# Row-pooling stage reworked: softmax weights from one exponential and fp32 pooling matmuls that read x1 directly, with the matching buffers, waits and vector-engine column steps

A Trainium2 kernel in raw Bass, reviewed for correctness before it was run.

## The reference

~~~python
import numpy as np
import jax
import jax.numpy as jnp
def _softmax(x, axis=-1):
    return jax.nn.softmax(x, axis=axis)
def _gelu(x):
    return jax.nn.gelu(x, approximate=True)
def _silu(x):
    return jax.nn.silu(x)
def _sigmoid(x):
    return jax.nn.sigmoid(x)
def _layernorm(x, axis=-1, eps=1e-05):
    m = jnp.mean(x, axis=axis, keepdims=True)
    v = jnp.var(x, axis=axis, keepdims=True)
    return (x - m) / jnp.sqrt(v + eps)
def _scatter_add(tgt, idx, src, axis=0):
    return tgt.at[idx].add(src)
def _segment_sum(src, seg, n):
    return jax.ops.segment_sum(src, seg, n)
kernel_name = 'mk_cond_resid_d2_seqx_r4_1a945f'
def setup_inputs(seed: int=0):
    np.random.seed(seed)
    _w = jnp.asarray
    def _rec_inputs():
        import jax
        import jax.numpy as jnp
        _rk = jax.random.key(seed)
        x = -7.109e-05 + 0.9999 * jax.random.normal(jax.random.fold_in(_rk, 1), (32, 256, 256), jnp.float32)
        _lenS = 256 - jax.random.randint(jax.random.fold_in(_rk, 7), (32,), 0, max(1, 256 // 4) + 1, jnp.int32)
        _lenS2 = 256 - jax.random.randint(jax.random.fold_in(_rk, 8), (32,), 0, max(1, 256 // 4) + 1, jnp.int32)
        itok_B_0_3 = jax.random.randint(jax.random.fold_in(_rk, 11), (32,), 0, 4, jnp.int32)
        itok_B_0_2 = jax.random.randint(jax.random.fold_in(_rk, 12), (32,), 0, 3, jnp.int32)
        return (x, itok_B_0_3, itok_B_0_2)
    x, itok_B_0_3, itok_B_0_2 = _rec_inputs()
    def _L0_cond_setup():
        import jax, jax.numpy as jnp
        import numpy as np
        D = 256
        RANK = 16
        ALPHA = 16.0
        SCALING = ALPHA / RANK
        N_LANG = 4
        B, S = (32, 512)
        key = jax.random.key(seed)
        k1, k2, k3, k4, k5 = jax.random.split(key, 5)
        x = jax.random.normal(k1, (B, S, D), dtype=jnp.float32)
        language_ids = jax.random.randint(k2, (B,), 0, N_LANG, dtype=jnp.int32)
        lora_A = jax.random.normal(k3, (N_LANG, RANK, D), dtype=jnp.float32) * 0.02
        lora_B = jax.random.normal(k4, (N_LANG, D, RANK), dtype=jnp.float32) * 0.02
        lang_embed = jax.random.normal(k5, (N_LANG, D), dtype=jnp.float32) * 0.02
        return {'x': x, 'language_ids': language_ids, 'lora_A': lora_A, 'lora_B': lora_B, 'lang_embed': lang_embed}
    _L0_cond_all = _L0_cond_setup()
    _L0_cond_in = {k: v for k, v in _L0_cond_all.items() if k in ('lora_A', 'lora_B', 'lang_embed')}
    del _L0_cond_all
    def _L1_cond_setup():
        import jax, jax.numpy as jnp
        import numpy as np
        NEG_INF = -1e+30
        key = jax.random.key(seed)
        k1, k2, k3, k4, k5 = jax.random.split(key, 5)
        B, S, D, A = (16, 256, 256, 64)
        hidden = jax.random.normal(k1, (B, S, D), dtype=jnp.float32)
        W1 = jax.random.normal(k2, (D, A), dtype=jnp.float32) / np.sqrt(D)
        b1 = jax.random.normal(k3, (A,), dtype=jnp.float32) * 0.01
        v = jax.random.normal(k4, (A,), dtype=jnp.float32) / np.sqrt(A)
        prompt_type_ids = jax.random.randint(k5, (B,), 0, 3, dtype=jnp.int32)
        return {'hidden': hidden, 'W1': W1, 'b1': b1, 'v': v, 'prompt_type_ids': prompt_type_ids}
    _L1_cond_all = _L1_cond_setup()
    _L1_cond_in = {k: v for k, v in _L1_cond_all.items() if k in ('W1', 'b1', 'v')}
    del _L1_cond_all
    return {'x': x, 'itok_B_0_3': itok_B_0_3, 'itok_B_0_2': itok_B_0_2, 'L0_cond_lora_A': _L0_cond_in['lora_A'], 'L0_cond_lora_B': _L0_cond_in['lora_B'], 'L0_cond_lang_embed': _L0_cond_in['lang_embed'], 'L1_cond_W1': _L1_cond_in['W1'], 'L1_cond_b1': _L1_cond_in['b1'], 'L1_cond_v': _L1_cond_in['v']}
def reference(x, itok_B_0_3, itok_B_0_2, L0_cond_lora_A, L0_cond_lora_B, L0_cond_lang_embed, L1_cond_W1, L1_cond_b1, L1_cond_v):
    import jax
    import jax.numpy as jnp
    def _L0_cond_ref(x, language_ids, lora_A, lora_B, lang_embed):
        import jax, jax.numpy as jnp
        import numpy as np
        D = 256
        RANK = 16
        ALPHA = 16.0
        SCALING = ALPHA / RANK
        N_LANG = 4
        B, S = (32, 512)
        A = lora_A[language_ids]
        Bm = lora_B[language_ids]
        emb = lang_embed[language_ids]
        t = jnp.einsum('bsd,brd->bsr', x, A)
        lora_out = jnp.einsum('bsr,bdr->bsd', t, Bm) * SCALING
        return lora_out + emb[:, None, :]
    def _L1_cond_ref(hidden, W1, b1, v, prompt_type_ids):
        import jax, jax.numpy as jnp
        import numpy as np
        NEG_INF = -1e+30
        B, S, D = hidden.shape
        attn_in = jnp.tanh(jnp.einsum('bsd,da->bsa', hidden, W1) + b1)
        scores = jnp.einsum('bsa,a->bs', attn_in, v)
        idx = jnp.arange(S)
        j = idx[:, None]
        l = idx[None, :]
        prefix_m = l <= j
        postfix_m = l >= j
        cloze_m = l != j
        pt = prompt_type_ids[:, None, None]
        mask = jnp.where(pt == 0, prefix_m[None], jnp.where(pt == 1, postfix_m[None], cloze_m[None]))
        masked_scores = jnp.where(mask, scores[:, None, :], NEG_INF)
        p = jax.nn.softmax(masked_scores, axis=-1)
        cnt = jnp.sum(mask, axis=-1).astype(hidden.dtype)
        pooled = jnp.einsum('bjl,bld->bjd', p, hidden) / cnt[..., None]
        return pooled
    x = x + _L0_cond_ref(x, itok_B_0_3, L0_cond_lora_A, L0_cond_lora_B, L0_cond_lang_embed)
    x = x + _L1_cond_ref(x, L1_cond_W1, L1_cond_b1, L1_cond_v, itok_B_0_2)
    return x
_drawn_inputs = setup_inputs
def setup_inputs(seed=0):
    import zlib
    import numpy as np
    out = dict(_drawn_inputs(seed))
    spreads = {}
    factors = {'L0_cond_lang_embed': 2.87, 'L1_cond_W1': 4.349, 'L1_cond_b1': 8.0, 'L1_cond_v': 4.502}
    for name, (base, spread) in spreads.items():
        noise = np.random.default_rng([zlib.crc32(name.encode()), seed]).standard_normal(out[name].shape)
        drawn = base * np.exp(spread * noise) if base else spread * noise
        out[name] = jnp.asarray(drawn.astype(out[name].dtype))
    for name, factor in factors.items():
        out[name] = (out[name] * factor).astype(out[name].dtype)
    return out
~~~

## The kernel before

This version passed the check below.

~~~python
import concourse.bass as bass
from concourse import mybir
from contextlib import ExitStack
def lora_prompt_pool_kernel(
    nc: bass.Bass,
    x: bass.AP,
    prompt_type: bass.AP,
    language: bass.AP,
    lora_A: bass.AP,
    lora_B: bass.AP,
    lang_embed: bass.AP,
    W1: bass.AP,
    b1: bass.AP,
    v: bass.AP,
    out: bass.AP,
):
    fp32 = mybir.dt.float32
    bf16 = mybir.dt.bfloat16
    f32r = mybir.dt.float32r
    i32 = mybir.dt.int32
    ALU = mybir.AluOpType
    ACT = mybir.ActivationFunctionType
    B, S, D = x.shape
    L, R, _ = lora_A.shape
    A = W1.shape[1]
    P = 128
    NS = S // P
    ND = D // P
    NT = 3
    U = 8
    V = 4
    T0 = A
    REP = 3
    TL = T0 + (REP - 1) * R
    M = T0 + REP * R
    K = M + 2
    DZ = D + 2
    NEG = -1e30
    BIG = 1e38
    LOG2E = 1.4426950408889634
    ROUND = 12582912.0
    LN2_HI = 0.693359375
    LN2_LO = -2.12194440e-4
    LN2 = 0.6931471805599453
    NUDGE = 6e-5
    x_v = x.rearrange("b (c p) d -> b p c d", p=P)
    out_v = out.rearrange("b (c p) d -> b p c d", p=P)
    ctx = ExitStack()
    with ctx:
        def sb(name, shape, dt=fp32):
            return ctx.enter_context(nc.sbuf_tensor(name, shape, dt))
        def sem(name):
            return ctx.enter_context(nc.semaphore(name))
        x_in = sb("x_in", [P, U, NS, D])
        x1 = sb("x1", [P, B, NS, DZ])
        xT = sb("xT", [P, 2, ND, S])
        tanh = sb("tanh", [2 * A, V, S])
        tT = sb("tT", [P, V, S], f32r)
        q = sb("q", [P, V, NS, S], f32r)
        yh = sb("yh", [P, V, NS, DZ], f32r)
        yl = sb("yl", [P, V, NS, DZ], f32r)
        o = sb("o", [P, V, NS, D])
        wall = sb("wall", [P, L, ND, M])
        wallB = sb("wallB", [P, L, D])
        wsel = sb("wsel", [P, V, ND, M])
        wselB = sb("wselB", [P, V, D], f32r)
        mask = sb("mask", [P, NT, NS, S], bf16)
        pick = sb("pick", [P, B, P], bf16)
        picked = sb("picked", [P, B])
        ident = sb("ident", [P, P])
        identb = sb("identb", [P, P], bf16)
        ones = sb("ones", [P, P])
        spare = sb("spare", [P, 1])
        lAn = sb("lAn", [L * R, D])
        lB = sb("lB", [P, L * ND, R])
        lBx = sb("lBx", [P, L * ND, P])
        hB = sb("hB", [P, L * D], f32r)
        rB = sb("rB", [P, L * D])
        w1 = sb("w1", [P, ND, A])
        own = sb("own", [L * R, L])
        G = sb("G", [L * R, L, A])
        b1r = sb("b1r", [1, A])
        v_sb = sb("v_sb", [2 * A, 1])
        v_hot = sb("v_hot", [2 * A, B // 2, B])
        v_row = sb("v_row", [2 * A, V, B])
        emb = sb("emb", [L, D])
        embT = sb("embT", [P, ND * L])
        biasL = sb("biasL", [L, A])
        bias = sb("bias", [A, B])
        ids_i = sb("ids_i", [P, 2, B], i32)
        ids = sb("ids", [P, 2, B])
        lang_hot = sb("lang_hot", [L, B])
        part = sb("part", [P, 1])
        low = sb("low", [P, 1])
        sign = sb("sign", [P, 1])
        cnt_t = sb("cnt_t", [P, NT, NS])
        cnt = sb("cnt", [P, B, NS])
        hot = sb("hot", [P, NT, B])
        type_i = sb("type_i", [B, 1], i32)
        type_r = sb("type_r", [B, 1])
        hot_r = sb("hot_r", [B, NT])
        cap = sb("cap", [B, NT])
        s_row = sb("s_row", [B, S])
        s_col = sb("s_col", [P, NS, B])
        n_col = sb("n_col", [P, NS, B])
        f_col = sb("f_col", [P, NS, B])
        g_col = sb("g_col", [P, NS, B])
        q_bias = sb("q_bias", [P, NS, B])
        n_row = sb("n_row", [B, S])
        pre = sb("pre", [B, S + 1])
        suf = sb("suf", [B, S + 1])
        m = sb("m", [B, 2, S])
        parts = sb("parts", [P, S], bf16)
        zc = sb("zc", [P, 2, NS])
        rz = sb("rz", [P, 2, NS])
        psum = ctx.enter_context(nc.psum_tensor("psum", [P, 8, 512], fp32))
        bank = [psum[:, i, :] for i in range(8)]
        xT_ps = [bank[0], bank[1]]
        proj_ps = [bank[2], bank[3]]
        lora_ps = [bank[4], bank[5]]
        score_ps = bank[6]
        work_ps = bank[7]
        arg_ps = [bank[0], bank[1]]
        pool_ps = [psum[:, 2:4, :], psum[:, 6:8, :]]
        core_loaded = sem("core_loaded")
        v_loaded = sem("v_loaded")
        more_loaded = sem("more_loaded")
        ident_ready = sem("ident_ready")
        consts = sem("consts")
        pick_ready = sem("pick_ready")
        mask_ready = sem("mask_ready")
        link_d = sem("link_d")
        small_T = sem("small_T")
        G_ready = sem("G_ready")
        folded = sem("folded")
        lBx_ready = sem("lBx_ready")
        B_T = sem("B_T")
        wall_ready = sem("wall_ready")
        rB_ready = sem("rB_ready")
        hB_ready = sem("hB_ready")
        wallB_ready = sem("wallB_ready")
        bias_L = sem("bias_L")
        bias_ready = sem("bias_ready")
        x_loaded = [sem(f"x_loaded{u}") for u in range(U)]
        transposed = sem("transposed")
        xT_ready = sem("xT_ready")
        w_selected = sem("w_selected")
        v_selected = sem("v_selected")
        b_selected = sem("b_selected")
        projected = sem("projected")
        tanh_ready = sem("tanh_ready")
        th_ready = sem("th_ready")
        t_ready = sem("t_ready")
        lora_done = sem("lora_done")
        scored = sem("scored")
        x1_ready = sem("x1_ready")
        s_row_ready = sem("s_row_ready")
        s_col_done = sem("s_col_done")
        link_row = sem("link_row")
        link_col = sem("link_col")
        f_ready = sem("f_ready")
        g_ready = sem("g_ready")
        max_ready = sem("max_ready")
        arg_ready = sem("arg_ready")
        q_ready = sem("q_ready")
        yh_ready = sem("yh_ready")
        yl_ready = sem("yl_ready")
        pooled = sem("pooled")
        z_ready = sem("z_ready")
        r_ready = sem("r_ready")
        o_ready = [sem(f"o_ready{j}") for j in range(NS)]
        stored = [sem(f"stored{k}") for k in range(V)]
        N_CORE, N_MORE = 5, 4
        block = ctx.enter_context(nc.Block())
        def exists(i, u):
            return not isinstance(i, int) or 0 <= i + u < B
        def reused(i, u, slots):
            return not isinstance(i, int) or i + u >= slots
        def of(t, i, u):
            if isinstance(i, int) or u < 0:
                return t[:, bass.ds(i + u, 1)]
            return t[:, u:][:, bass.ds(i, 1)]
        def over(eng, body):
            for u in range(U):
                body(0, u)
            with eng.Fori(U, B - 2 * U + 1, U) as i:
                for u in range(U):
                    body(i, u)
            for u in range(U):
                body(B - U, u)
        @block.sync
        def _(sp):
            for dst, src in (
                (lB[:, 0:L, :], lora_B[:, 0:P, :].rearrange("l p r -> p l r")),
                (lB[:, L:2 * L, :], lora_B[:, P:2 * P, :].rearrange("l p r -> p l r")),
                (w1[:], W1.rearrange("(c p) a -> p c a", p=P)),
            ):
                sp.dma_start(dst, src).then_inc(core_loaded, 16)
            for k, src in enumerate((language, prompt_type)):
                sp.dma_start(ids_i[:, k, :], src.rearrange("(a n) -> a n", a=1).to_broadcast([P, B])).then_inc(more_loaded, 16)
            def load(i, u):
                b = i + u
                if reused(i, u, U):
                    sp.wait_ge(x1_ready, b - U + 1)
                sp.dma_start(x_in[:, u % U, :, :], x_v[bass.ds(b, 1), :, :, :].rearrange("b p c d -> (b p) c d")
                             ).then_inc(x_loaded[u % U], 16)
            over(sp, load)
            def store(i, u):
                b = i + u
                if isinstance(i, int) and b == B - 1:
                    for j in range(NS):
                        sp.wait_ge(o_ready[j], B)
                        sp.dma_start(out[b, j * P:(j + 1) * P, :], o[:, u % V, j, :]).then_inc(stored[u % V], 16)
                    return
                sp.wait_ge(o_ready[NS - 1], b + 1)
                sp.dma_start(out_v[bass.ds(b, 1), :, :, :].rearrange("b p c d -> (b p) c d"), o[:, u % V, :, :]
                             ).then_inc(stored[u % V], 16)
            over(sp, store)
            for k in range(V):
                sp.wait_ge(stored[k], 16 * (B // V + (k == V - 1)))
        @block.gpsimd
        def _(pool):
            nc.gpsimd.memset(ones[:], 1.0).then_inc(consts, 1)
            pool.wait_ge(consts, 1)
            for dst in (ident, identb):
                nc.gpsimd.affine_select(out=dst[:], in_=ones[:], compare_op=ALU.is_equal, fill=0.0, base=0,
                                        pattern=[[-1, P]], channel_multiplier=1).then_inc(ident_ready, 1)
            nc.gpsimd.affine_select(out=own[:], in_=ones[0:L * R, 0:L], compare_op=ALU.is_ge, fill=0.0, base=0,
                                    pattern=[[-R, L]], channel_multiplier=1).then_inc(consts, 1)
            pool.wait_ge(consts, 2)
            nc.gpsimd.affine_select(out=own[:], in_=own[:], compare_op=ALU.is_ge, fill=0.0, base=R - 1,
                                    pattern=[[R, L]], channel_multiplier=-1).then_inc(ident_ready, 1)
            nc.gpsimd.iota(part[:], pattern=[[0, 1]], base=0, channel_multiplier=1,
                           allow_small_or_imprecise_dtypes=True)
            nc.gpsimd.memset(low[:], 0.0)
            nc.gpsimd.memset(mask[:], 0.0)
            nc.gpsimd.memset(parts[:], 0.0).then_inc(consts, 1)
            pool.wait_ge(consts, 3)
            nc.gpsimd.affine_select(out=low[:], in_=low[:], compare_op=ALU.not_equal, fill=1.0, base=-(K - 1),
                                    pattern=[[0, 1]], channel_multiplier=1).then_inc(consts, 1)
            pool.wait_ge(consts, 4)
            nc.gpsimd.affine_select(out=sign[:], in_=ones[:, 0:1], compare_op=ALU.is_ge, fill=0.0, base=-(T0 + R),
                                    pattern=[[0, 1]], channel_multiplier=1).then_inc(consts, 1)
            pool.wait_ge(consts, 5)
            nc.gpsimd.affine_select(out=sign[:], in_=sign[:], compare_op=ALU.is_ge, fill=0.0, base=T0 + 2 * R - 1,
                                    pattern=[[0, 1]], channel_multiplier=-1).then_inc(consts, 1)
            pool.wait_ge(consts, 6)
            nc.gpsimd.tensor_tensor(low[:], low[:], sign[:], ALU.add).then_inc(consts, 1)
            pool.wait_ge(consts, 7)
            nc.gpsimd.tensor_scalar(sign[:], low[:], -2.0, 1.0, ALU.mult, ALU.add).then_inc(consts, 1)
            pool.wait_ge(v_loaded, 16 * 2)
            for h in range(2):
                if h == 1:
                    pool.wait_ge(consts, 9)
                nc.gpsimd.affine_select(out=v_hot[h * A:(h + 1) * A, :, :],
                                        in_=v_sb[h * A:(h + 1) * A, :].rearrange("p (a c) -> p a c", a=1).to_broadcast([A, B // 2, B]),
                                        compare_op=ALU.is_equal, fill=0.0, base=h, pattern=[[2, B // 2], [-1, B]],
                                        channel_multiplier=0).then_inc(consts, 1)
            pool.wait_ge(consts, 10)
            for c in range(NS):
                for t, base, step in ((0, c * P + 1, 1), (1, S - c * P, -1), (2, S - 1, 0)):
                    nc.gpsimd.iota(cnt_t[:, t, c:c + 1], pattern=[[0, 1]], base=base, channel_multiplier=step,
                                   allow_small_or_imprecise_dtypes=True)
            nc.gpsimd.memset(x1[:, :, :, D:DZ], 1.0).then_inc(consts, 1)
            pool.wait_ge(consts, NCONST)
            def mask_part(n):
                c, t = n // NT, n % NT
                compare, base, step = ((ALU.is_ge, -c * P, 1), (ALU.is_ge, c * P, -1), (ALU.not_equal, c * P, -1))[t]
                nc.gpsimd.affine_select(out=mask[:, t, c, :], in_=mask[:, t, c, :], compare_op=compare, fill=NEG,
                                        base=base, pattern=[[step, S]], channel_multiplier=-step).then_inc(mask_ready, 1)
            def select(i, u):
                b = i + u
                lang = pool.value_load(of(ids_i[0:1, 0, :], i, u), min_val=0, max_val=L - 1)
                if isinstance(i, int) and b == 0:
                    pool.wait_ge(wall_ready, 3)
                if reused(i, u, V):
                    pool.wait_ge(projected, b - V + 1)
                nc.gpsimd.tensor_copy(wsel[:, u % V, :, :], wall[:, bass.ds(lang, 1), :, :].rearrange("p a c n -> p (a c) n")
                                      ).then_inc(w_selected, 1)
                if u % 2 == 0:
                    if reused(i, u, 2 * V):
                        pool.wait_ge(scored, b - 2 * V + 2)
                    pool.wait_ge(w_selected, b + 1)
                    nc.gpsimd.tensor_copy(v_row[:, u // 2 % V, :], v_hot[:].rearrange("p k n -> p (k n)")[:, bass.ds(b * (B // 2), B)]
                                          ).then_inc(v_selected, 2)
                if isinstance(i, int) and i == 0 and u < NT * NS:
                    mask_part(u)
            pool.wait_ge(more_loaded, 16 * N_MORE)
            over(pool, select)
        @block.tensor
        def _(pe):
            def transpose(i, u):
                b = i + u
                pe.wait_ge(x_loaded[u % U], i * (16 // U) + 16 * (u // U + 1))
                if reused(i, u, 2):
                    pe.wait_ge(xT_ready, b - 1)
                for c in range(ND):
                    for s in range(NS):
                        last = nc.tensor.transpose(xT_ps[u % 2][:, c * S + s * P:c * S + (s + 1) * P],
                                                   x_in[:, u % U, s, c * P:(c + 1) * P], ident[:])
                last.then_inc(transposed, 1)
            def project(i, u):
                b = i + u
                pe.wait_ge(xT_ready, b + 1)
                pe.wait_ge(w_selected, b + 1)
                if reused(i, u, 2):
                    pe.wait_ge(tanh_ready, b - 1)
                    pe.wait_ge(t_ready, b - 1)
                for c in range(ND):
                    last = nc.tensor.matmul(proj_ps[u % 2][0:M, 0:S], wsel[:, u % V, c, :],
                                            xT[:, u % 2, c, :], start=(c == 0), stop=(c == ND - 1))
                last.then_inc(projected, 1)
            def expand(i, u):
                b = i + u
                pe.wait_ge(t_ready, b + 1)
                pe.wait_ge(b_selected, b + 1)
                if reused(i, u, 2):
                    pe.wait_ge(x1_ready, b - 1)
                for s in range(NS):
                    last = nc.tensor.matmul(lora_ps[u % 2][:, s * D:(s + 1) * D], tT[T0:K, u % V, s * P:(s + 1) * P],
                                            wselB[T0:K, u % V, :], start=True, stop=True)
                last.then_inc(lora_done, 1)
            def score(i, u):
                b = i + u
                pe.wait_ge(tanh_ready, b + 1)
                pe.wait_ge(v_selected, b + 1)
                first, final = (isinstance(i, int) and i + u == n for n in (1, B - 1))
                nc.tensor.matmul(score_ps[0:B, 0:S], v_row[:, u // 2 % V, :], tanh[:, u // 2 % V, :],
                                 start=first, stop=final).then_inc(scored, 2)
            def keep_warm(n):
                for _ in range(n):
                    nc.tensor.matmul(bank[6][:, 0:P], ident[:], ones[:], start=True, stop=True)
            W = work_ps
            pe.wait_ge(ident_ready, 1)
            keep_warm(9)
            pe.wait_ge(core_loaded, 16 * N_CORE)
            pe.wait_ge(ident_ready, 3)
            for c in range(ND):
                nc.tensor.matmul(W[0:L * R, 192:192 + A], lB[:, c * L:(c + 1) * L, :].rearrange("p l r -> p (l r)"), w1[:, c, :],
                                 start=(c == 0), stop=(c == ND - 1))
            for c in range(ND):
                nc.tensor.transpose(bank[1][:, 64 * c:64 * c + L * R], lAn[:, c * P:(c + 1) * P], ident[0:L * R, 0:L * R])
                last = nc.tensor.transpose(W[:, 128 + L * c:128 + L * (c + 1)], emb[:, c * P:(c + 1) * P], ident[0:L, 0:L])
            last.then_inc(small_T, 1)
            keep_warm(2)
            pe.wait_ge(G_ready, 1)
            for c in range(ND):
                nc.tensor.matmul(bank[2 + c][:, 0:L * A], lAn[:, c * P:(c + 1) * P],
                                 G[:].rearrange("k l a -> k (l a)"), start=True, stop=True).then_inc(folded, 1)
            transpose(0, 0)
            pe.wait_ge(more_loaded, 16 * N_MORE)
            pe.wait_ge(lBx_ready, 1)
            for c in range(ND):
                nc.tensor.matmul(bank[6][0:L, B:B + A], embT[:, c * L:(c + 1) * L], w1[:, c, :], start=(c == 0), stop=False)
            nc.tensor.matmul(bank[6][0:L, B:B + A], ones[0:1, 0:L], b1r[:], start=False, stop=True).then_inc(bias_L, 1)
            for l in range(L):
                for c in range(ND):
                    last = nc.tensor.transpose(bank[4 + l // 2][:, (l % 2) * D + c * P:(l % 2) * D + (c + 1) * P],
                                               lBx[:, c * L + l, :], ident[:])
            last.then_inc(B_T, 1)
            pe.wait_ge(bias_L, 2)
            nc.tensor.matmul(bank[6][0:A, 0:B], biasL[:], lang_hot[:], start=True, stop=True).then_inc(bias_L, 1)
            pe.wait_ge(wall_ready, 3)
            def step(i, u):
                if exists(i, u + 1):
                    transpose(i, u + 1)
                project(i, u)
                if exists(i, u - 2):
                    expand(i, u - 2)
                    if u % 2 == 1:
                        score(i, u - 2)
            over(pe, step)
            score(B - U, U - 1)
            expand(B - U, U - 2)
            pe.wait_ge(s_row_ready, 1)
            for s in range(NS):
                last = nc.tensor.transpose(work_ps[:, s * B:(s + 1) * B], s_row[:, s * P:(s + 1) * P], ident[0:B, 0:B])
            last.then_inc(s_col_done, 1)
            keep_warm(16)
            pe.wait_ge(mask_ready, NT * NS)
            pe.wait_ge(pick_ready, U)
            def argument(i, u):
                b = i + u
                kind = pe.value_load(of(ids_i[0:1, 1, :], i, u), min_val=0, max_val=NT - 1)
                if isinstance(i, int) and b == 0:
                    pe.wait_ge(max_ready, 1)
                if reused(i, u, 2):
                    pe.wait_ge(q_ready, b - 1)
                nc.tensor.matmul(arg_ps[u % 2][:, :], identb[:],
                                 mask[:, bass.ds(kind, 1), :, :].rearrange("p a c n -> p (a c n)"),
                                 start=True, stop=False)
                for s in range(NS):
                    last = nc.tensor.matmul(arg_ps[u % 2][:, s * S:(s + 1) * S],
                                            of(pick, i, u).rearrange("p a n -> p (a n)"),
                                            parts[:], start=False, stop=(s == NS - 1))
                last.then_inc(arg_ready, 1)
            def pool_rows(i, u):
                b = i + u
                pe.wait_ge(q_ready, b + 1)
                pe.wait_ge(yl_ready, b + 1)
                for j in range(NS):
                    if reused(i, u, 2):
                        pe.wait_ge(o_ready[j], b - 1)
                    for s in range(NS):
                        for k, part_y in enumerate((yh, yl)):
                            last = nc.tensor.matmul(pool_ps[u % 2][:, j, 0:DZ], q[:, u % V, s, j * P:(j + 1) * P],
                                                    part_y[:, u % V, s, :], start=(s + k == 0), stop=(s + k == NS))
                last.then_inc(pooled, 1)
            argument(0, 0)
            argument(0, 1)
            def row_step(i, u):
                if exists(i, u + 2):
                    argument(i, u + 2)
                pool_rows(i, u)
                if isinstance(i, int) and i + u == 0:
                    expand(B - U, U - 1)
            over(pe, row_step)
        @block.scalar
        def _(act):
            for dst, src in (
                (lAn[:], lora_A.rearrange("l r d -> (l r) d")),
                (emb[:], lang_embed),
            ):
                act.dma_start(dst, src).then_inc(core_loaded, 16)
            act.wait_ge(consts, 1)
            nc.scalar.activation(spare[:], ones[:, 0:1], ACT.Tanh)
            for h in range(2):
                act.dma_start(v_sb[h * A:(h + 1) * A, :], v.rearrange("(a o) -> a o", o=1)).then_inc(v_loaded, 16)
            for dst, src in (
                (b1r[:], b1.rearrange("(o a) -> o a", o=1)),
                (type_i[:], prompt_type.rearrange("(n a) -> n a", a=1)),
            ):
                act.dma_start(dst, src).then_inc(more_loaded, 16)
            def copy_xT(i, u):
                b = i + u
                act.wait_ge(transposed, b + 1)
                if reused(i, u, 2):
                    act.wait_ge(projected, b - 1)
                nc.scalar.copy(xT[:, u % 2, :, :].rearrange("p c n -> p (c n)"), xT_ps[u % 2][:]).then_inc(xT_ready, 1)
            act.wait_ge(small_T, 1)
            for k in range(REP):
                last = nc.scalar.copy(wall[:, :, :, A + k * R:A + (k + 1) * R],
                                      bank[1][:, 0:128].rearrange("p (c l r) -> p l c r", c=ND, l=L))
            last.then_inc(wall_ready, 1)
            copy_xT(0, 0)
            act.wait_ge(B_T, 1)
            nc.scalar.copy(hB[:, 0:2 * D], bank[4][:]).then_inc(hB_ready, 1)
            act.wait_ge(bias_L, 3)
            nc.scalar.copy(bias[:], bank[6][0:A, 0:B]).then_inc(bias_ready, 1)
            copy_xT(0, 1)
            act.wait_ge(rB_ready, 1)
            nc.scalar.copy(hB[:, 2 * D:4 * D], bank[5][:]).then_inc(hB_ready, 1)
            act.wait_ge(bias_ready, 1)
            def high_t(i, u):
                b = i + u
                act.wait_ge(projected, b + 1)
                if reused(i, u, V):
                    act.wait_ge(lora_done, b - V + 1)
                nc.scalar.copy(tT[T0:M, u % V, :], proj_ps[u % 2][T0:M, 0:S]).then_inc(th_ready, 1)
            def squash(i, u):
                b = i + u
                act.wait_ge(projected, b + 1)
                if reused(i, u, 2 * V):
                    act.wait_ge(scored, b - 2 * V + 2 - u % 2)
                nc.scalar.activation(tanh[u % 2 * A:(u % 2 + 1) * A, u // 2 % V, :], proj_ps[u % 2][0:A, 0:S], ACT.Tanh,
                                     bias=of(bias, i, u)).then_inc(tanh_ready, 1)
            def step(i, u):
                if exists(i, u + 1) and not (isinstance(i, int) and i + u == 0):
                    copy_xT(i, u + 1)
                if isinstance(i, int) and i + u == B - 1:
                    squash(i, u)
                    high_t(i, u)
                else:
                    high_t(i, u)
                    squash(i, u)
            over(act, step)
            act.wait_ge(f_ready, 1)
            nc.scalar.activation(g_col[:], f_col[:], ACT.Exp).then_inc(g_ready, 1)
            act.wait_ge(g_ready, 1)
            def high_y(i, u):
                b = i + u
                if reused(i, u, V):
                    act.wait_ge(pooled, b - V + 1)
                if isinstance(i, int) and i + u >= B - 3:
                    act.wait_ge(x1_ready, b + 1)
                for s in range(NS):
                    last = nc.scalar.activation(yh[:, u % V, s, :], of(x1[:, :, s, :], i, u).rearrange("p a d -> p (a d)"),
                                                ACT.Copy, scale=of(g_col[:, s, :], i, u))
                last.then_inc(yh_ready, 1)
            def powers(i, u):
                b = i + u
                act.wait_ge(arg_ready, b + 1)
                if reused(i, u, V):
                    act.wait_ge(pooled, b - V + 1)
                for s in range(NS):
                    last = nc.scalar.activation(q[:, u % V, s, :], arg_ps[u % 2][:, s * S:(s + 1) * S], ACT.Exp,
                                                bias=of(q_bias[:, s, :], i, u), scale=LN2)
                last.then_inc(q_ready, 1)
            high_y(0, 0)
            powers(0, 0)
            high_y(0, 1)
            powers(0, 1)
            high_y(0, 2)
            def row_step(i, u):
                if exists(i, u + 2):
                    powers(i, u + 2)
                if exists(i, u + 3):
                    high_y(i, u + 3)
            over(act, row_step)
        @block.vector
        def _(dve):
            chain = [0]
            def link(ins):
                chain[0] += 1
                ins.then_inc(link_d, 1)
                dve.wait_ge(link_d, chain[0])
            W = work_ps
            nc.vector.memset(tT[T0:P, :, :].bitcast(fp32), 1.0)
            nc.vector.memset(pre[:, 0:1], -BIG)
            nc.vector.memset(suf[:, S:S + 1], -BIG)
            link(nc.vector.memset(lBx[:], 0.0))
            dve.wait_ge(ident_ready, 2)
            nc.vector.tensor_tensor(picked[:], ident[:, 0:B], ident[:, B:2 * B], ALU.add)
            dve.wait_ge(core_loaded, 16 * N_CORE)
            for k in range(REP):
                nc.vector.tensor_copy(lBx[:, :, T0 + k * R:T0 + (k + 1) * R], lB[:])
            dve.wait_ge(small_T, 1)
            dve.wait_ge(ident_ready, 3)
            nc.vector.tensor_tensor(G[:], W[0:L * R, 192:192 + A].rearrange("p (l a) -> p l a", l=1).to_broadcast([L * R, L, A]),
                                    own[:].rearrange("p (l a) -> p l a", a=1).to_broadcast([L * R, L, A]), ALU.mult
                                    ).then_inc(G_ready, 1)
            link(nc.vector.tensor_copy(embT[:], W[:, 128:128 + ND * L]))
            nc.vector.tensor_copy(lBx[:, :, M:K], embT[:].rearrange("p (k a) -> p k a", a=1).to_broadcast([P, L * ND, 2])
                                  ).then_inc(lBx_ready, 1)
            for c in range(ND):
                dve.wait_ge(folded, c + 1)
                nc.vector.tensor_tensor(wall[:, :, c, 0:A], bank[2 + c][:, 0:L * A].rearrange("p (l a) -> p l a", l=L),
                                        w1[:, c:c + 1, :].to_broadcast([P, L, A]), ALU.add).then_inc(wall_ready, 1)
            dve.wait_ge(more_loaded, 16 * N_MORE)
            link(nc.vector.tensor_copy(ids[:], ids_i[:]))
            dve.wait_ge(bias_L, 1)
            nc.vector.tensor_copy(biasL[:], bank[6][0:L, B:B + A])
            dve.wait_ge(consts, 8)
            nc.vector.tensor_scalar(lang_hot[:], ids[0:L, 0, :], part[0:L, :], None, ALU.is_equal).then_inc(bias_L, 1)
            dve.wait_ge(B_T, 1)
            nc.vector.tensor_scalar(rB[:, 2 * D:4 * D], bank[5][:], low[:], None, ALU.mult).then_inc(rB_ready, 1)
            dve.wait_ge(hB_ready, 1)
            nc.vector.tensor_scalar(rB[:, 0:2 * D], bank[4][:], low[:], None, ALU.mult).then_inc(rB_ready, 1)
            dve.wait_ge(hB_ready, 2)
            dve.wait_ge(rB_ready, 2)
            nc.vector.scalar_tensor_tensor(wallB[:].rearrange("p l d -> p (l d)"), hB[:].bitcast(fp32),
                                           sign[:], rB[:], ALU.mult, ALU.add).then_inc(wallB_ready, 1)
            def types(part_of_it):
                if part_of_it == 0:
                    nc.vector.tensor_copy(type_r[:], type_i[:])
                    for t in range(NT):
                        last = nc.vector.tensor_single_scalar(hot[:, t, :], ids[:, 1, :], float(t), op=ALU.is_equal)
                    link(last)
                elif part_of_it == 1:
                    for t in range(NT):
                        last = nc.vector.tensor_single_scalar(hot_r[:, t:t + 1], type_r[:], float(t), op=ALU.is_equal)
                    link(last)
                    for t, forbidden in ((0, 1), (1, 0), (2, 2)):
                        last = nc.vector.tensor_scalar(cap[:, t:t + 1], hot_r[:, forbidden:forbidden + 1], -2 * BIG, BIG,
                                                       ALU.mult, ALU.add)
                    link(last)
                else:
                    t = part_of_it - 2
                    for c in range(NS):
                        if t == 0:
                            last = nc.vector.tensor_scalar(cnt[:, :, c], hot[:, t, :], cnt_t[:, t, c:c + 1], None, ALU.mult)
                        else:
                            last = nc.vector.scalar_tensor_tensor(cnt[:, :, c], hot[:, t, :], cnt_t[:, t, c:c + 1],
                                                                  cnt[:, :, c], ALU.mult, ALU.add)
                    link(last)
            def pick_part(n):
                group = slice(n * B // U, (n + 1) * B // U)
                nc.vector.tensor_scalar(pick[:, group, :], picked[:, group].rearrange("p (b a) -> p b a", a=1
                                                                                      ).to_broadcast([P, B // U, P]),
                                        -1.0, None, ALU.mult).then_inc(pick_ready, 1)
            def select_B(i, u):
                b = i + u
                lang = dve.value_load(of(ids_i[0:1, 0, :], i, u), min_val=0, max_val=L - 1)
                if reused(i, u, V):
                    dve.wait_ge(lora_done, b - V + 1)
                nc.vector.tensor_copy(wselB[:, u % V, :], wallB[:, bass.ds(lang, 1), :].rearrange("p a n -> p (a n)")
                                      ).then_inc(b_selected, 1)
            dve.wait_ge(wallB_ready, 1)
            def low_t(i, u):
                b = i + u
                dve.wait_ge(th_ready, b + 1)
                nc.vector.tensor_tensor(tT[TL:M, u % V, :], proj_ps[u % 2][TL:M, 0:S], tT[TL:M, u % V, :].bitcast(fp32),
                                        ALU.subtract).then_inc(t_ready, 1)
            def add_lora(i, u):
                b = i + u
                dve.wait_ge(lora_done, b + 1)
                nc.vector.tensor_tensor(of(x1[:, :, :, 0:D], i, u).rearrange("p a c d -> p (a c) d"),
                                        lora_ps[u % 2][:].rearrange("p (c d) -> p c d", c=NS),
                                        x_in[:, u % U, :, :], ALU.add).then_inc(x1_ready, 1)
            def step(i, u):
                if isinstance(i, int) and i + u == B - 1:
                    return
                low_t(i, u)
                select_B(i, u)
                if isinstance(i, int) and i == 0 and 2 <= u < 2 + NT + 2:
                    types(u - 2)
                elif isinstance(i, int) and (i > 0 or u == U - 1):
                    pick_part(u)
                if exists(i, u - 2):
                    add_lora(i, u - 2)
            dve.wait_ge(consts, NCONST)
            over(dve, step)
            def low_y(i, u, s):
                b = i + u
                if s == 0:
                    dve.wait_ge(yh_ready, b + 1)
                    if reused(i, u, V):
                        dve.wait_ge(pooled, b - V + 1)
                ins = nc.vector.scalar_tensor_tensor(yl[:, u % V, s, :], of(x1[:, :, s, :], i, u).rearrange("p a d -> p (a d)"),
                                                     of(g_col[:, s, :], i, u), yh[:, u % V, s, :].bitcast(fp32),
                                                     ALU.mult, ALU.subtract)
                if s == NS - 1:
                    ins.then_inc(yl_ready, 1)
            dve.wait_ge(scored, B)
            row, col = link_row, link_col
            nc.vector.tensor_scalar(n_row[:], score_ps[0:B, 0:S], LOG2E, ROUND, ALU.mult, ALU.add).then_inc(row, 1)
            nc.vector.tensor_copy(s_row[:], score_ps[0:B, 0:S]).then_inc(s_row_ready, 1)
            dve.wait_ge(row, 1)
            nc.vector.tensor_scalar(n_row[:], n_row[:], ROUND, None, ALU.subtract).then_inc(row, 1)
            dve.wait_ge(row, 2)
            nc.vector.tensor_tensor_scan(pre[:, 1:S + 1], n_row[:], cap[:, 0:1].to_broadcast([B, S]), -BIG, ALU.max, ALU.min
                                         ).then_inc(row, 1)
            dve.wait_ge(s_col_done, 1)
            nc.vector.tensor_copy(s_col[:].rearrange("p s b -> p (s b)"), work_ps[:, 0:NS * B]).then_inc(col, 1)
            nc.vector.tensor_tensor_scan(suf[:, S - 1::-1], n_row[:, ::-1], cap[:, 1:2].to_broadcast([B, S]), -BIG, ALU.max, ALU.min
                                         ).then_inc(row, 1)
            dve.wait_ge(col, 1)
            nc.vector.tensor_scalar(n_col[:], s_col[:], LOG2E, ROUND, ALU.mult, ALU.add).then_inc(col, 1)
            dve.wait_ge(row, 4)
            nc.vector.tensor_tensor(m[:, 0, :], pre[:, 0:S], suf[:, 1:S + 1], ALU.max).then_inc(row, 1)
            dve.wait_ge(col, 2)
            nc.vector.tensor_scalar(n_col[:], n_col[:], ROUND, None, ALU.subtract).then_inc(col, 1)
            dve.wait_ge(col, 3)
            nc.vector.scalar_tensor_tensor(f_col[:], n_col[:], -LN2_HI, s_col[:], ALU.mult, ALU.add).then_inc(col, 1)
            nc.vector.tensor_scalar(q_bias[:], n_col[:], LN2, NUDGE, ALU.mult, ALU.add)
            dve.wait_ge(col, 4)
            nc.vector.scalar_tensor_tensor(f_col[:], n_col[:], -LN2_LO, f_col[:], ALU.mult, ALU.add).then_inc(f_ready, 1)
            dve.wait_ge(row, 5)
            nc.vector.scalar_tensor_tensor(m[:, 1, :], n_row[:], cap[:, 2:3], m[:, 0, :], ALU.min, ALU.max).then_inc(row, 1)
            dve.wait_ge(row, 6)
            nc.vector.tensor_copy(parts[0:B, :], m[:, 1, :]).then_inc(row, 1)
            dve.wait_ge(row, 7)
            nc.vector.tensor_tensor(parts[B:2 * B, :], m[:, 1, :], parts[0:B, :], ALU.subtract).then_inc(max_ready, 1)
            low_t(B - U, U - 1)
            dve.wait_ge(g_ready, 1)
            for s in range(NS):
                low_y(0, 0, s)
            select_B(B - U, U - 1)
            add_lora(B - U, U - 3)
            add_lora(B - U, U - 2)
            for s in range(NS):
                low_y(0, 1, s)
            def output(i, u):
                b = i + u
                k = u % 2
                if reused(i, u, V):
                    dve.wait_ge(stored[u % V], i * (16 // V) + 16 * (u // V))
                dve.wait_ge(pooled, b + 1)
                nc.vector.tensor_tensor(zc[:, k, :], pool_ps[k][:, :, D], of(cnt, i, u).rearrange("p a c -> p (a c)"),
                                        ALU.mult).then_inc(z_ready, 1)
                if exists(i, u + 2):
                    low_y(i, u + 2, 0)
                dve.wait_ge(z_ready, b + 1)
                nc.vector.reciprocal(rz[:, k, :], zc[:, k, :]).then_inc(r_ready, 1)
                if exists(i, u + 2):
                    low_y(i, u + 2, 1)
                dve.wait_ge(r_ready, b + 1)
                for j in range(NS):
                    nc.vector.scalar_tensor_tensor(o[:, u % V, j, :], pool_ps[k][:, j, 0:D], rz[:, k, j:j + 1],
                                                   of(x1[:, :, j, 0:D], i, u).rearrange("p a d -> p (a d)"),
                                                   ALU.mult, ALU.add).then_inc(o_ready[j], 1)
            def row_step(i, u):
                output(i, u)
                if isinstance(i, int) and i + u == 1:
                    add_lora(B - U, U - 1)
            over(dve, row_step)
NCONST = 11
_INS = ['x', 'itok_B_0_2', 'itok_B_0_3', 'L0_cond_lora_A', 'L0_cond_lora_B', 'L0_cond_lang_embed',
        'L1_cond_W1', 'L1_cond_b1', 'L1_cond_v']
def kernel(**inputs):
    import numpy as _np
    import concourse.bacc as _bacc
    from concourse import mybir as _mybir
    from concourse.bass_utils import run_bass_kernel_spmd as _run
    nc = _bacc.Bacc("TRN2", target_bir_lowering=False, num_devices=1)
    arrays, args = {}, []
    for name in _INS:
        a = _np.ascontiguousarray(inputs[name])
        arrays[f"in_{name}"] = a
        args.append(nc.dram_tensor(f"in_{name}", a.shape, _mybir.dt.from_np(a.dtype), kind="ExternalInput").ap())
    out = nc.dram_tensor("out", inputs["x"].shape, _mybir.dt.float32, kind="ExternalOutput").ap()
    lora_prompt_pool_kernel(nc, *args, out)
    r = _run(nc, [arrays], core_ids=[0])
    return r.results[0]["out"]
~~~

## The change

The pooling stage used to factor each softmax weight into a power of two and a per-column factor, and it split the scaled rows into two float32r halves. The new version computes each weight in one ScalarE pass as exp(LN2 * arg + s). It then multiplies the weights by x1 in plain fp32, with the ones column of x1 still giving the denominator. This removes `yh`, `yl`, `g_col`, `f_col`, `n_col`, `q_bias` and the vector and scalar work that filled them. New waits on `t_ready`, `x1_ready` and `s_col_ready` replace the ordering that `yl_ready` and `f_ready` used to give.

~~~diff
--- before.py
+++ after.py
@@ -33,17 +33,14 @@
     REP = 3
     TL = T0 + (REP - 1) * R
     M = T0 + REP * R
     K = M + 2
-    DZ = D + 2
+    DZ = D + 1
     NEG = -1e30
     BIG = 1e38
     LOG2E = 1.4426950408889634
     ROUND = 12582912.0
-    LN2_HI = 0.693359375
-    LN2_LO = -2.12194440e-4
     LN2 = 0.6931471805599453
-    NUDGE = 6e-5
     x_v = x.rearrange("b (c p) d -> b p c d", p=P)
     out_v = out.rearrange("b (c p) d -> b p c d", p=P)
     ctx = ExitStack()
     with ctx:
@@ -55,11 +52,9 @@
         x1 = sb("x1", [P, B, NS, DZ])
         xT = sb("xT", [P, 2, ND, S])
         tanh = sb("tanh", [2 * A, V, S])
         tT = sb("tT", [P, V, S], f32r)
-        q = sb("q", [P, V, NS, S], f32r)
-        yh = sb("yh", [P, V, NS, DZ], f32r)
-        yl = sb("yl", [P, V, NS, DZ], f32r)
+        q = sb("q", [P, V, NS, S])
         o = sb("o", [P, V, NS, D])
         wall = sb("wall", [P, L, ND, M])
         wallB = sb("wallB", [P, L, D])
         wsel = sb("wsel", [P, V, ND, M])
@@ -101,12 +96,8 @@
         hot_r = sb("hot_r", [B, NT])
         cap = sb("cap", [B, NT])
         s_row = sb("s_row", [B, S])
         s_col = sb("s_col", [P, NS, B])
-        n_col = sb("n_col", [P, NS, B])
-        f_col = sb("f_col", [P, NS, B])
-        g_col = sb("g_col", [P, NS, B])
-        q_bias = sb("q_bias", [P, NS, B])
         n_row = sb("n_row", [B, S])
         pre = sb("pre", [B, S + 1])
         suf = sb("suf", [B, S + 1])
         m = sb("m", [B, 2, S])
@@ -156,16 +147,12 @@
         x1_ready = sem("x1_ready")
         s_row_ready = sem("s_row_ready")
         s_col_done = sem("s_col_done")
         link_row = sem("link_row")
-        link_col = sem("link_col")
-        f_ready = sem("f_ready")
-        g_ready = sem("g_ready")
         max_ready = sem("max_ready")
+        s_col_ready = sem("s_col_ready")
         arg_ready = sem("arg_ready")
         q_ready = sem("q_ready")
-        yh_ready = sem("yh_ready")
-        yl_ready = sem("yl_ready")
         pooled = sem("pooled")
         z_ready = sem("z_ready")
         r_ready = sem("r_ready")
         o_ready = [sem(f"o_ready{j}") for j in range(NS)]
@@ -396,16 +383,19 @@
                 last.then_inc(arg_ready, 1)
             def pool_rows(i, u):
                 b = i + u
                 pe.wait_ge(q_ready, b + 1)
-                pe.wait_ge(yl_ready, b + 1)
+                if isinstance(i, int) and b == 0:
+                    pe.wait_ge(t_ready, B)
+                if isinstance(i, int) and b >= B - 3:
+                    pe.wait_ge(x1_ready, b + 1)
                 for j in range(NS):
                     if reused(i, u, 2):
                         pe.wait_ge(o_ready[j], b - 1)
                     for s in range(NS):
-                        for k, part_y in enumerate((yh, yl)):
-                            last = nc.tensor.matmul(pool_ps[u % 2][:, j, 0:DZ], q[:, u % V, s, j * P:(j + 1) * P],
-                                                    part_y[:, u % V, s, :], start=(s + k == 0), stop=(s + k == NS))
+                        last = nc.tensor.matmul(pool_ps[u % 2][:, j, 0:DZ], q[:, u % V, s, j * P:(j + 1) * P],
+                                                of(x1[:, :, s, 0:DZ], i, u).rearrange("p a d -> p (a d)"),
+                                                start=(s == 0), stop=(s == NS - 1))
                 last.then_inc(pooled, 1)
             argument(0, 0)
             argument(0, 1)
             def row_step(i, u):
@@ -473,40 +463,23 @@
                 else:
                     high_t(i, u)
                     squash(i, u)
             over(act, step)
-            act.wait_ge(f_ready, 1)
-            nc.scalar.activation(g_col[:], f_col[:], ACT.Exp).then_inc(g_ready, 1)
-            act.wait_ge(g_ready, 1)
-            def high_y(i, u):
-                b = i + u
-                if reused(i, u, V):
-                    act.wait_ge(pooled, b - V + 1)
-                if isinstance(i, int) and i + u >= B - 3:
-                    act.wait_ge(x1_ready, b + 1)
-                for s in range(NS):
-                    last = nc.scalar.activation(yh[:, u % V, s, :], of(x1[:, :, s, :], i, u).rearrange("p a d -> p (a d)"),
-                                                ACT.Copy, scale=of(g_col[:, s, :], i, u))
-                last.then_inc(yh_ready, 1)
+            act.wait_ge(s_col_ready, 1)
             def powers(i, u):
                 b = i + u
                 act.wait_ge(arg_ready, b + 1)
                 if reused(i, u, V):
                     act.wait_ge(pooled, b - V + 1)
                 for s in range(NS):
                     last = nc.scalar.activation(q[:, u % V, s, :], arg_ps[u % 2][:, s * S:(s + 1) * S], ACT.Exp,
-                                                bias=of(q_bias[:, s, :], i, u), scale=LN2)
+                                                bias=of(s_col[:, s, :], i, u), scale=LN2)
                 last.then_inc(q_ready, 1)
-            high_y(0, 0)
             powers(0, 0)
-            high_y(0, 1)
             powers(0, 1)
-            high_y(0, 2)
             def row_step(i, u):
                 if exists(i, u + 2):
                     powers(i, u + 2)
-                if exists(i, u + 3):
-                    high_y(i, u + 3)
             over(act, row_step)
         @block.vector
         def _(dve):
             chain = [0]
@@ -609,72 +582,43 @@
                 if exists(i, u - 2):
                     add_lora(i, u - 2)
             dve.wait_ge(consts, NCONST)
             over(dve, step)
-            def low_y(i, u, s):
-                b = i + u
-                if s == 0:
-                    dve.wait_ge(yh_ready, b + 1)
-                    if reused(i, u, V):
-                        dve.wait_ge(pooled, b - V + 1)
-                ins = nc.vector.scalar_tensor_tensor(yl[:, u % V, s, :], of(x1[:, :, s, :], i, u).rearrange("p a d -> p (a d)"),
-                                                     of(g_col[:, s, :], i, u), yh[:, u % V, s, :].bitcast(fp32),
-                                                     ALU.mult, ALU.subtract)
-                if s == NS - 1:
-                    ins.then_inc(yl_ready, 1)
             dve.wait_ge(scored, B)
-            row, col = link_row, link_col
+            row = link_row
             nc.vector.tensor_scalar(n_row[:], score_ps[0:B, 0:S], LOG2E, ROUND, ALU.mult, ALU.add).then_inc(row, 1)
             nc.vector.tensor_copy(s_row[:], score_ps[0:B, 0:S]).then_inc(s_row_ready, 1)
             dve.wait_ge(row, 1)
             nc.vector.tensor_scalar(n_row[:], n_row[:], ROUND, None, ALU.subtract).then_inc(row, 1)
             dve.wait_ge(row, 2)
             nc.vector.tensor_tensor_scan(pre[:, 1:S + 1], n_row[:], cap[:, 0:1].to_broadcast([B, S]), -BIG, ALU.max, ALU.min
                                          ).then_inc(row, 1)
-            dve.wait_ge(s_col_done, 1)
-            nc.vector.tensor_copy(s_col[:].rearrange("p s b -> p (s b)"), work_ps[:, 0:NS * B]).then_inc(col, 1)
             nc.vector.tensor_tensor_scan(suf[:, S - 1::-1], n_row[:, ::-1], cap[:, 1:2].to_broadcast([B, S]), -BIG, ALU.max, ALU.min
                                          ).then_inc(row, 1)
-            dve.wait_ge(col, 1)
-            nc.vector.tensor_scalar(n_col[:], s_col[:], LOG2E, ROUND, ALU.mult, ALU.add).then_inc(col, 1)
+            dve.wait_ge(s_col_done, 1)
+            nc.vector.tensor_copy(s_col[:].rearrange("p s b -> p (s b)"), work_ps[:, 0:NS * B]).then_inc(s_col_ready, 1)
             dve.wait_ge(row, 4)
             nc.vector.tensor_tensor(m[:, 0, :], pre[:, 0:S], suf[:, 1:S + 1], ALU.max).then_inc(row, 1)
-            dve.wait_ge(col, 2)
-            nc.vector.tensor_scalar(n_col[:], n_col[:], ROUND, None, ALU.subtract).then_inc(col, 1)
-            dve.wait_ge(col, 3)
-            nc.vector.scalar_tensor_tensor(f_col[:], n_col[:], -LN2_HI, s_col[:], ALU.mult, ALU.add).then_inc(col, 1)
-            nc.vector.tensor_scalar(q_bias[:], n_col[:], LN2, NUDGE, ALU.mult, ALU.add)
-            dve.wait_ge(col, 4)
-            nc.vector.scalar_tensor_tensor(f_col[:], n_col[:], -LN2_LO, f_col[:], ALU.mult, ALU.add).then_inc(f_ready, 1)
             dve.wait_ge(row, 5)
             nc.vector.scalar_tensor_tensor(m[:, 1, :], n_row[:], cap[:, 2:3], m[:, 0, :], ALU.min, ALU.max).then_inc(row, 1)
             dve.wait_ge(row, 6)
             nc.vector.tensor_copy(parts[0:B, :], m[:, 1, :]).then_inc(row, 1)
             dve.wait_ge(row, 7)
             nc.vector.tensor_tensor(parts[B:2 * B, :], m[:, 1, :], parts[0:B, :], ALU.subtract).then_inc(max_ready, 1)
             low_t(B - U, U - 1)
-            dve.wait_ge(g_ready, 1)
-            for s in range(NS):
-                low_y(0, 0, s)
             select_B(B - U, U - 1)
             add_lora(B - U, U - 3)
             add_lora(B - U, U - 2)
-            for s in range(NS):
-                low_y(0, 1, s)
             def output(i, u):
                 b = i + u
                 k = u % 2
                 if reused(i, u, V):
                     dve.wait_ge(stored[u % V], i * (16 // V) + 16 * (u // V))
                 dve.wait_ge(pooled, b + 1)
                 nc.vector.tensor_tensor(zc[:, k, :], pool_ps[k][:, :, D], of(cnt, i, u).rearrange("p a c -> p (a c)"),
                                         ALU.mult).then_inc(z_ready, 1)
-                if exists(i, u + 2):
-                    low_y(i, u + 2, 0)
                 dve.wait_ge(z_ready, b + 1)
                 nc.vector.reciprocal(rz[:, k, :], zc[:, k, :]).then_inc(r_ready, 1)
-                if exists(i, u + 2):
-                    low_y(i, u + 2, 1)
                 dve.wait_ge(r_ready, b + 1)
                 for j in range(NS):
                     nc.vector.scalar_tensor_tensor(o[:, u % V, j, :], pool_ps[k][:, j, 0:D], rz[:, k, j:j + 1],
                                                    of(x1[:, :, j, 0:D], i, u).rearrange("p a d -> p (a d)"),
~~~

## The check

The check is the build for the chip, then a run in the instruction-level simulator with its race detector on. The run must end, and the outputs must be finite and agree with the reference within bounds. The ways it can end:

A. it passes
B. a data race: two accesses to the same memory (SBUF, PSUM or DRAM) that nothing orders, a PSUM bank conflict among them
C. a semaphore race: a wait that different increments can meet, or an increment or clear that is not ordered with a wait and can change what the wait sees
D. deadlock or hang: instructions wait on each other for ever, whether the build finds the cycle, the simulator stops, or the run times out
E. NaN or inf turns up in an output or on the way
F. wrong values: finite, but they differ from the reference by more than the check allows
G. a read of memory that was never written or still holds another tile's data, or an access out of bounds
H. the build refuses the kernel: no space, an operand or instruction that the hardware rules do not allow, or a check of the builder such as low-precision accumulation
I. the chip stops the program with an error

## The review, before the run

**x1, now read by TensorE (greatest risk).** DVE writes it in `add_lora` and increments `x1_ready`. `pool_rows` waits on `x1_ready` only for `b >= B - 3`, that is b = 29, 30, 31, for 30, 31, 32.
- For b = 0..28, the earlier `expand(B - U, U - 2)` has b = 30 and executes `pe.wait_ge(x1_ready, b - 1)`, which is 29. Rows 0..28 are therefore written before the first pooling matmul, with no gap at 28/29.
- The ones column comes from the GpSimd memset under `consts` 11. DVE waits for `NCONST` before any `add_lora`, so `x1_ready` carries that order to TensorE.
- `output` reads x1 on DVE after `pooled`, which follows the same waits.

**Banks 2 and 3 (`pool_ps[0]`, formerly `proj_ps`).** The last readers are `squash(31)`, `high_t(31)` and the late `low_t(B - U, U - 1)`.
- ScalarE finishes its reads before `powers(0, 0)`, and `q_ready` >= 1 covers that.
- DVE's read is covered by the new `pe.wait_ge(t_ready, B)`. `t_ready` gets one increment per `low_t`: 31 in the loop and one late, so 32.

**Banks 6 and 7 (`pool_ps[1]`).** DVE reads bank 6 for `n_row` and `s_row`, and bank 7 for `s_col`. The `s_col` copy increments `s_col_ready`. ScalarE waits for it before `powers`, and TensorE waits for `q_ready` 2 before `pool_rows` b = 1. `keep_warm(16)` writes bank 6 only after `s_row_ready`.

**Reuse of pool banks.** Each j waits for `o_ready[j]` >= b - 1, so `output(b - 2)` has read the bank. The column-D read for `zc` comes earlier on DVE. Through `pooled`, the same chain orders the rewrite of `rz[k]` after its last read.

**q slots.** There are four, and `powers(b)` waits for `pooled` >= b - 3. **arg slots:** there are two, and `argument(b)` waits for `q_ready` >= b - 1.

**Deadlock.** `pool_rows(0)` needs `low_t(31)`. That needs only `th_ready` 32 and DVE's scan chain, which depends on `scored` and `s_col_done`; TensorE issues both earlier. `expand(31)`, after `pool_rows(0)`, needs `b_selected` 32 and `x1_ready` 30. DVE reaches both before `output(0)`, since `add_lora(29)` and `add_lora(30)` need `lora_done` 30 and 31 from before the row phase. `add_lora(31)` follows `output(1)`, and only `pool_rows(31)` needs it.

**link_row.** The increments are two for `n_row`, `pre` 3, `suf` 4, `m0` 5, `m1` 6 and `parts` 7. The waits at 1, 2, 4, 5, 6 and 7 match. Moving the `s_col` copy after the `suf` scan changes no count. Every changed semaphore has one incrementing engine.

**Shapes.** DZ is 257, so a pooling output takes 257 of a bank's 512 fp32 columns. The Trainium skill's "TensorE: Matmul & The Clock Gate" page allows 512 moving columns for all dtypes. `x1[:, :, :, D:DZ]` is one column, fully set. The even width of 258 went with float32r, and q and x1 are now both fp32. SBUF use falls. All of q is written before it is read.

**Numerics.** A weight is exp(s_l - ln2 * n_max_j). n_max is the rounded base-2 maximum over the allowed columns, so the exponent is at most about 0.35. Each row has a term near 0.7 or more, so z is safely positive. Masked entries give about -6.9e29 before exp, finite, and go to 0. A common factor cancels in z, so dropping `NUDGE` and the split constants is consistent. The Trainium skill's "ScalarE: Activation LUTs" page gives exp a measured error of up to 165 ULP, about 1e-5 relative. fp32 products avoid float32r rounding.

**Least trusted place.** The moving operand `of(x1[:, :, s, 0:DZ], i, u)` is an fp32 matmul operand with a register-held offset and an odd width. The passing kernel has register-held matmul operands only in bf16 (`mask`, `pick`), although ScalarE and DVE already used this x1 slice in the same form. Nothing in the notes forbids it.

Chances: A 90%, B 3%, C 1%, D 1%, E 1%, F 2%, G 0.5%, H 1%, I 0.5%.

Forecast: A

## The result

The version passed the check. It also gave the right result on a Trainium2 chip.

## An earlier try

An earlier version of this change failed with a data race:

~~~text
PsumBankConflict: PSUM bank conflict (core 0): PE WRITE(psum) and the earlier DVE READ(psum) both use PSUM bank 3, partitions 96-127, and nothing orders them: the earlier instruction is DVE instruction #145 and engine PE is only synchronized with DVE instructions through #144. Two engines may not access one 2048-byte PSUM bank within the same 32-partition quadrant at the same time, reads included and whether or not their bytes overlap (here partitions 96-111 on DVE and 0-127 on PE): the bank is one single-ported RAM per partition and the hardware does not arbitrate. On trn2 the NEFF runs to completion and NRT reports TRAINIUM_NC_ERROR_TYPE_PSUM_COLLISION (NRT_EXEC_COMPLETED_WITH_ERR, code 1004), a colliding read can return corrupted data and a colliding Activation or DVE write is mostly dropped; measured for every pairing of a PE write, an Activation read or write and a DVE read or write in one block, clean across quadrants and across banks. Order the two with a semaphore wait, or put them on different banks. (neuron-cc's scheduler fences such pairs, in a pass concourse does not run; Tile serializes the accesses to each PSUM bank.)
[cut]
~~~

From that version to this one:

~~~diff
--- before.py
+++ after.py
@@ -384,6 +384,8 @@
             def pool_rows(i, u):
                 b = i + u
                 pe.wait_ge(q_ready, b + 1)
+                if isinstance(i, int) and b == 0:
+                    pe.wait_ge(t_ready, B)
                 if isinstance(i, int) and b >= B - 3:
                     pe.wait_ge(x1_ready, b + 1)
                 for j in range(NS):
~~~

## Why

**What decides it.** The earlier try and this version differ by two lines, `if isinstance(i, int) and b == 0:` and `pe.wait_ge(t_ready, B)`. Without them the race detector stopped the run. With them the check passed.

**Which access raced.** The tool reports a DVE read of bank 3 on partitions 96-111. `TL` is 64 + 2·16 = 96 and `M` is 64 + 3·16 = 112, so the read is `low_t`'s `proj_ps[u % 2][TL:M, 0:S]`. Bank 3 is `proj_ps[1]`, used by odd rows.

The odd rows up to 29 are already ordered. `expand(B - U, U - 2)` is row 30 and executes `pe.wait_ge(t_ready, b + 1)`, that is 31, before pooling begins. What remains is the late `low_t(B - U, U - 1)`, row 31.

The PE write is `pool_rows` for row 0. `pool_ps[0]` is `psum[:, 2:4, :]`, so j = 1 writes bank 3 on all 128 partitions.

**Why the change exposed it.** In the old kernel `pool_rows(0)` waited on `yl_ready`. DVE raised that in `low_y(0, 0, s)`, which follows `low_t(B - U, U - 1)` in DVE order. The wait was about `yl`, but it also protected bank 3. Deleting `yl` deleted that edge.

The other waits do not replace it. `max_ready` is raised by the DVE instruction directly before the late `low_t`, which fits "only synchronized with DVE instructions through #144". `q_ready` comes from ScalarE, whose last DVE dependencies also lie before that read. `expand(B - U, U - 1)` does wait for `t_ready` 32, but PE issues it after `pool_rows(0)`.

`t_ready` gets 31 increments in the loop and one late, 32 in all. The late `low_t` needs nothing from pooling, so the new wait cannot deadlock.

**x1 as a matmul operand.** Rows 0 to 28 are covered by row 30's `pe.wait_ge(x1_ready, b - 1)`, which is 29. Rows 29 to 31 have `pe.wait_ge(x1_ready, b + 1)`.

By reading, that wait is a second cover. For row b, `pe.wait_ge(o_ready[j], b - 1)` follows `output(b - 2)`, and DVE runs `add_lora(B - U, U - 1)` right after `output(1)`. Removing the `x1_ready` line should therefore not race (not run).

**s_col and bank 7.** `act.wait_ge(s_col_ready, 1)` orders the bias read. The chain `max_ready` to `arg_ready` also covers it, because DVE copies `s_col` before it raises `max_ready`. Dropping `s_col_ready` should be harmless (not run). The same `max_ready` edge orders the `s_col` copy's read of bank 7 before PE writes there.

**Numbers.** Every weight in one output row uses the same rounded maximum, so the largest term lies between about 0.71 and 1.41. An error in `LN2 * n` is common to the row and cancels against the ones column. That is why the split constants could go; a constant factor such as the one from `NUDGE` cancels too. A slip that paired q with a denominator from another exponential would lose this (not run).

**Not settled.** No error margin against the reference is shown, and no run isolates the fp32 matmuls from the other changes.

## On a chip

This version also gave the right result on a Trainium2 chip, so the fp32 operand with a register-held offset and 257 columns works there. A simulator pass alone leaves open real engine timing. The chip result shown is a single statement, with no error size and no timing.

## The review in hindsight

The review forecast A and was right. The deciding step was under banks 2 and 3: "DVE's read is covered by the new `pe.wait_ge(t_ready, B)`", with 31 increments in the loop and one late. The earlier try shows that exactly this line separates a race from a pass.

The review did not say that `yl_ready` had carried this edge before, though the diff shows the deletion; that would have explained why the line is needed.

It ranked x1 as the greatest risk and credited rows 29 to 31 to the `x1_ready` wait. That credit was correct; it did not mention that, by reading, `o_ready` orders them too. The one race on record was on bank 3, not on x1. The place it trusted least, the x1 moving operand, held in both the simulator and the chip run.

## What to carry to other kernels

When a change deletes a buffer and its semaphore, list everything that semaphore's producer had done earlier in its own program order; the deleted wait may also have ordered an unrelated PSUM bank. Then find a remaining wait, issued before the access in question, that reaches past each of those instructions: here the same `t_ready` wait existed in `expand`, but one call too late. Check banks rather than tensor names, since the Trainium skill's "PSUM — Partial Sum Buffer" page says two engines collide on one bank and quadrant even when their bytes do not overlap.
